# A change to a kernel

A Trainium2 kernel in Tile. Each change is traced through the code before it is run; then its result is given, and at the end why.

## The inputs

From the reference program:

~~~python
kernel_name = 'mk_adj_resnorm_d4_adj_256_1f9602'
~~~

The reference program's inputs, by name, type and shape:

~~~text
x: float32 [4096, 256]
adj: float32 [4096, 4096]
L0_gnn_W: float32 [512, 256]
L0_gnn_b: float32 [256]
L1_gnn_W1: float32 [64, 256]
L1_gnn_W2: float32 [64, 64]
L1_gnn_W3: float32 [64, 256]
L1_gnn_U1: float32 [2, 256, 256]
L1_gnn_U2: float32 [2, 256, 256]
L1_gnn_ln_g: float32 [256]
L1_gnn_ln_b: float32 [256]
L2_gnn_weight: float32 [513, 256]
L2_gnn_bias: float32 [256]
L3_gnn_W: float32 [256, 256]
L3_gnn_b: float32 [256]
~~~

## The kernel

This version passes the check below. Lines that stand in the diff are not repeated here, as marked.

~~~python
import math
from contextlib import ExitStack
import numpy as np
import concourse.bass as bass
import concourse.tile as tile
from concourse import mybir
from concourse.masks import make_identity
from concourse._compat import with_exitstack
F32 = mybir.dt.float32
I32 = mybir.dt.int32
F32R = mybir.dt.float32r
AF = mybir.ActivationFunctionType
ALU = mybir.AluOpType
AX = mybir.AxisListType
PSUM = bass.MemoryType.PSUM
DRAM = bass.MemoryType.DRAM
P = 128
D = 256
DA = 64
STEPS = 2
TOP_P = 0.9
LN_EPS = 1e-5
UPPER = -4096
BITS_HI = 0x3F800001
# ... lines 25 to 30 stand in the diff
def gnn_stack(ctx, tc, x, adjt, adjn, w0, b0, w1t, w2t, w3t, u1t, u2t, ln_g, ln_b, w2, b2, w3, b3, out):
    nc = tc.nc
    N = x.shape[0]
    NT = N // P
    LC = min(512, N)
    NLC = N // LC
    JP = min(8, NT)
    NJP = NT // JP
    J0 = min(4, NT)
    BITS_LO = int(np.array(0.09 / N, np.float32).view(np.int32))
    const = ctx.enter_context(tc.tile_pool(name="const", bufs=1))
    xpool = ctx.enter_context(tc.tile_pool(name="xpool", bufs=2))
    work = ctx.enter_context(tc.tile_pool(name="work", bufs=2))
    dram = ctx.enter_context(tc.tile_pool(name="dram", bufs=1, space=DRAM))
    ps_acc = ctx.enter_context(tc.tile_pool(name="ps_acc", bufs=2, space=PSUM))
    ps_tr = ctx.enter_context(tc.tile_pool(name="ps_tr", bufs=2, space=PSUM))
    ps_mm = ctx.enter_context(tc.tile_pool(name="ps_mm", bufs=2, space=PSUM))
    ps_lg = ctx.enter_context(tc.tile_pool(name="ps_lg", bufs=2, space=PSUM))
    keys = ExitStack()
    kT = keys.enter_context(tc.tile_pool(name="keys", bufs=1)).tile([P, N], F32, name="kT")
    ident = const.tile([P, P], F32, name="ident")
    make_identity(nc, ident)
    ones_row = const.tile([1, P], F32, name="ones_row")
    nc.vector.memset(ones_row, 1.0)
    ones_col = const.tile([P, 1], F32, name="ones_col")
    nc.vector.memset(ones_col, 1.0)
    mhalf = const.tile([P, 1], F32, name="mhalf")
    nc.vector.memset(mhalf, -0.5)
    deg1 = const.tile([P, NT], F32, name="deg1")
    rs = const.tile([P, NT], F32, name="rs")
# ... lines 61 to 69 stand in the diff
    def all_rows(t):
        return t.rearrange("(t p) d -> p t d", p=P)
    def load_w(pool, src, name):
        t = pool.tile([P, src.shape[0] // P, src.shape[1]], F32, name=name)
        nc.scalar.dma_start(t, src.rearrange("(c p) o -> p c o", p=P))
        return t
    def load_row(pool, src, name):
        t = pool.tile([1, src.shape[0]], F32, name=name)
        nc.scalar.dma_start(t, src[None, :])
        return t
    def load_bcast(pool, src, name):
        t = pool.tile([P, src.shape[0]], F32, name=name)
        nc.scalar.dma_start(t, src[None, :].to_broadcast([P, src.shape[0]]))
        return t
    def adj_piece(pool, src, it, c, tag, jp=JP, dt=F32):
        t = pool.tile([P, jp, P], dt, tag=tag, name=f"{tag}_{it}_{c}", bufs=4)
        (nc.gpsimd if dt is F32R else nc.sync).dma_start(t, src[it, :, c * jp : (c + 1) * jp, :])
        return t
    def split(pool, dst, src, tag="up"):
        up = pool.tile(list(src.shape), I32, tag=tag, name=tag, bufs=2)
        nc.vector.tensor_scalar(up, src.bitcast(I32), UPPER, None, op0=ALU.bitwise_and)
        nc.scalar.copy(dst[:, :, :D], up.bitcast(F32))
        nc.vector.tensor_sub(dst[:, :, D:], src, up.bitcast(F32))
    def adj_matmul(pool, acc, it, halves, jp, each=None):
        for c in range(NT // jp):
            a = adj_piece(pool, adjt, it, c, "adjt", jp, F32R)
            for j in range(jp):
                jt = c * jp + j
                nc.tensor.matmul(acc, a[:, j, :], halves(jt), start=(jt == 0), stop=(jt == NT - 1))
            if each is not None:
                each(c, a)
    def transposed(*srcs):
        n = 2 * len(srcs)
        ps = ps_tr.tile([P, 4, P], F32, tag="tr", name="tr")
        for s, src in enumerate(srcs):
            for c in range(2):
                nc.tensor.transpose(ps[:, 2 * s + c, :], src[:, c * P : (c + 1) * P], ident)
        t = work.tile([P, 4, P], F32, tag="xt", name="xt")
        nc.scalar.copy(t[:, :n, :], ps[:, :n, :])
        return t
    def ln_stats(t):
        st = work.tile([P, 6], F32, tag="bn6", name="bn6")
        nc.vector.bn_stats(st, t)
        mv = work.tile([P, 2], F32, tag="bn2", name="bn2")
        nc.vector.bn_aggr(mv, st)
        ve = work.tile([P, 1], F32, tag="ve", name="ve")
        nc.vector.tensor_scalar(ve, mv[:, 1:2], LN_EPS, None, op0=ALU.add)
        r = work.tile([P, 1], F32, tag="rstd", name="rstd")
        nc.gpsimd.tensor_tensor(r, ve, mhalf, op=ALU.pow)
        return mv, r
    def ln_apply(dst, t, stats):
        mv, r = stats
        nc.vector.tensor_scalar(dst, t, mv[:, 0:1], r, op0=ALU.subtract, op1=ALU.mult)
    def make_kT(n, it, xt):
        ps = ps_mm.tile([P, D], F32, tag="mm", name="k_ps")
        for c in range(2):
            nc.tensor.matmul(ps[:DA, :P], w3t_sb[:, c, :], xt[:, c, :], start=(c == 0), stop=(c == 1))
        nc.scalar.copy(kT[DA * n : DA * (n + 1), it * P : (it + 1) * P], ps[:DA, :P])
    with tc.tile_pool(name="l0", bufs=1) as l0, tc.tile_pool(name="l0w", bufs=2) as l0w:
        x0 = xpool.tile([P, NT, D], F32, tag="X", name="x0")
        x0h = l0.tile([P, NT, 2 * D], F32R, name="x0h")
        xr = all_rows(x)
        for c in range(NJP):
            s = slice(c * JP, (c + 1) * JP)
            nc.scalar.dma_start(x0[:, s, :], xr[:, s, :])
            for h in range(2):
                s = slice(c * JP + h * JP // 2, c * JP + (h + 1) * JP // 2)
                split(l0, x0h[:, s, :], x0[:, s, :])
        ones_r = l0.tile([P, 2], F32R, name="ones_r")
        nc.vector.tensor_copy(ones_r, ones_col.to_broadcast([P, 2]))
        w0_sb = load_w(l0, w0, "w0_sb")
        b0_sb = load_row(l0, b0, "b0_sb")
        w1t_sb = load_w(const, w1t, "w1t_sb")
        w3t_sb = load_w(const, w3t, "w3t_sb")
        w2t_sb = const.tile([DA, DA], F32, name="w2t_sb")
        nc.scalar.dma_start(w2t_sb, w2t)
        x1 = xpool.tile([P, NT, D], F32, tag="X", name="x1")
        def l0_main(it):
            acc = ps_acc.tile([P, 512], F32, tag="acc", name="acc")
            pn = ps_lg.tile([P, 512], F32, tag="lg", name="nef_ps")
            pd = ps_lg.tile([P, 512], F32, tag="lg", name="deg_ps")
            def products(c, a):
                b = adj_piece(l0w, adjn, it, c, "adjn", J0, F32R)
                for j in range(J0):
                    jt = c * J0 + j
                    nc.tensor.matmul(pn[:, :P], a[:, j, :], b[:, j, :], start=(jt == 0), stop=(jt == NT - 1))
                    nc.tensor.matmul(pd[:, :2], a[:, j, :], ones_r, start=(jt == 0), stop=(jt == NT - 1))
            adj_matmul(l0w, acc, it, lambda jt: x0h[:, jt, :], J0, products)
            junk = l0w.tile([P, P], F32, tag="diag", name="diag")
            nc.vector.scalar_tensor_tensor(junk, pn[:, :P], 1.0, ident, op0=ALU.mult, op1=ALU.mult,
                                           accum_out=nef[:, it : it + 1])
            deg = pd[:, 0:1]
            rd = work.tile([P, 1], F32, tag="rdeg", name="rdeg")
            nc.vector.tensor_scalar(rd, deg, 1.0, None, op0=ALU.max)
            nc.vector.reciprocal(rd, rd)
            d1 = deg1[:, it : it + 1]
            nc.vector.tensor_scalar(d1, deg, 1.0, None, op0=ALU.add)
            nc.vector.reciprocal(rs[:, it : it + 1], d1)
            nc.gpsimd.tensor_tensor(dinv[:, it : it + 1], d1, mhalf, op=ALU.pow)
            return acc, rd
        def l0_end(it, acc, rd):
            agg = work.tile([P, D], F32, tag="agg", name="agg")
            nc.scalar.activation(agg, acc[:, :D], AF.Copy, scale=rd)
            nc.vector.scalar_tensor_tensor(agg, acc[:, D:], rd, agg, op0=ALU.mult, op1=ALU.add)
            xi = x0[:, it, :]
            xt = transposed(xi, agg)
            ps = ps_mm.tile([P, D], F32, tag="mm", name="h_ps")
            for c in range(4):
                nc.tensor.matmul(ps, xt[:, c, :], w0_sb[:, c, :], start=(c == 0), stop=False)
            nc.tensor.matmul(ps, ones_row, b0_sb, start=False, stop=True)
            t = work.tile([P, D], F32, tag="t", name="t")
            nc.vector.scalar_tensor_tensor(t, ps, 0.0, xi, op0=ALU.max, op1=ALU.add)
            ln_apply(x1[:, it, :], t, ln_stats(t))
            nc.sync.dma_start(rows(x1_d, it), x1[:, it, :])
            make_kT(0, it, transposed(x1[:, it, :]))
        run = None
        for it in range(NT):
            new = l0_main(it)
            if run is not None:
                l0_end(it - 1, *run)
            run = new
        l0_end(NT - 1, *run)
    with tc.tile_pool(name="l1", bufs=1) as l1, tc.tile_pool(name="l1w", bufs=2) as l1w:
# ... lines 193 to 206 stand in the diff
            q1 = work.tile([DA, P], F32, tag="q1", name="q1")
            nc.scalar.copy(q1, ps[:DA, :P])
            ps = ps_mm.tile([P, D], F32, tag="mm", name="q_ps")
            nc.tensor.matmul(ps[:DA, :P], w2t_sb, q1, start=True, stop=True)
            qT = work.tile([P, P], F32, tag="qT", name="qT")
            nc.scalar.copy(qT[lo:hi, :], ps[:DA, :P])
            return qT[lo:hi, :]
        def logits_chunk(n, l, qT, c):
            s = slice(c * LC, (c + 1) * LC)
            pl = ps_lg.tile([P, 512], F32, tag="lg", name="lg")
# ... lines 217 to 249 stand in the diff
            nc.vector.memset(lo[:, 0:1], BITS_LO)
            nc.vector.tensor_copy(mass[id(lo)], st["z"])
            nc.vector.memset(hi[:, 0:1], BITS_HI)
            nc.vector.memset(mass[id(hi)], 0.0)
            for k in range(PROBES):
                if k == 0:
                    nc.vector.memset(pr[:, 0:1], (BITS_LO + BITS_HI) // 2)
                else:
                    a, b, c = small("pa"), small("pb"), small("pc")
                    nc.vector.tensor_sub(a, mass[id(hi)], thr)
                    nc.vector.tensor_sub(b, mass[id(lo)], mass[id(hi)])
                    nc.vector.tensor_sub(c, lo[:, 0:1], hi[:, 0:1])
                    nc.vector.reciprocal(b, b)
                    nc.vector.scalar_tensor_tensor(a, a, -AIM, b, op0=ALU.mult, op1=ALU.mult)
                    nc.vector.tensor_scalar(a, a, 0.05, None, op0=ALU.max)
                    nc.vector.scalar_tensor_tensor(a, a, 0.95, c, op0=ALU.min, op1=ALU.mult)
                    nc.vector.tensor_add(pr[:, 0:1], a, hi[:, 0:1])
                nc.vector.scalar_tensor_tensor(junk, e, pr[:, 0:1].bitcast(F32), e, op0=ALU.is_ge, op1=ALU.mult,
                                               accum_out=mass[id(pr)])
                f = small("pf", 1, I32)
                nc.vector.tensor_tensor(f, mass[id(pr)], thr, op=ALU.is_ge)
                nc.vector.copy_predicated(lo, f.to_broadcast([P, 2]), pr)
                f = small("pf", 1, I32)
                nc.vector.tensor_tensor(f, mass[id(pr)], thr, op=ALU.is_lt)
                nc.vector.copy_predicated(hi, f.to_broadcast([P, 2]), pr)
            st["base"] = mass[id(hi)]
            nc.vector.scalar_tensor_tensor(junk, e, hi[:, 0:1].bitcast(F32), e, op0=ALU.is_lt, op1=ALU.mult)
            st["cand"] = cand = small("cand", 8 * ngr)
            groups(junk, cand)
# ... lines 279 to 287 stand in the diff
                if r + 1 < rounds:
                    nc.vector.match_replace(cand, t8, cand, -3e38)
# ... lines 290 to 375 stand in the diff
            st["sc"] = sc = small("sc")
# ... lines 377 to 388 stand in the diff
                for j in range(G):
                    nc.tensor.transpose(ps[:, j, :], e[:, (g * G + j) * P : (g * G + j + 1) * P], ident)
                ats[g] = l1w.tile([P, 4, P], F32, tag="at", name="at")
                nc.scalar.copy(ats[g][:, :G, :], ps[:, :G, :])
            if st is not None:
# ... lines 394 to 408 stand in the diff
                                         stop=(jt == NT - 1))
                for f in ops.get(g, ()):
# ... lines 411 to 430 stand in the diff
            ps = ps_mm.tile([P, D], F32, tag="mm", name="z_ps")
            for c in range(4):
                u = cur["u1" if c < 2 else "u2"]
                nc.tensor.matmul(ps, xt[:, c, :], u[:, c % 2, :], start=(c == 0), stop=False)
            nc.tensor.matmul(ps, ident, res, start=False, stop=True)
            h = work.tile([P, D], F32, tag="h", name="h")
            nc.scalar.copy(h, ps)
            if n + 1 < STEPS:
# ... lines 439 to 504 stand in the diff
        for n in range(STEPS):
            if n:
                xa = xpool.tile([P, NT, D], F32, tag="X", name="xa")
                xr_d = all_rows(xa_d)
                for c in range(NJP):
                    s = slice(c * JP, (c + 1) * JP)
                    nc.sync.dma_start(xa[:, s, :], xr_d[:, s, :])
                cur["xf"], cur["xa"] = cur["xf_next"], xa
            if n + 1 < STEPS:
                cur["xf_next"] = xpool.tile([P, NT, D], F32, tag="X", name="xf_next")
            load_u(n)
            run_step(n)
    keys.close()
    with tc.tile_pool(name="l23", bufs=1) as l23:
        w2_sb = load_w(l23, w2[: 2 * D, :], "w2_sb")
        w2e_sb = load_bcast(l23, w2[2 * D, :], "w2e_sb")
        b2_sb = load_row(l23, b2, "b2_sb")
# ... lines 522 to 528 stand in the diff
            nc.sync.dma_start(x2c, x2r[:, s, :])
            split(l23, x2h[:, s, :], x2c)
        yh = [xpool.tile([P, NT // 2, 2 * D], F32R, tag="X", name=f"yh{k}") for k in range(2)]
        dinv2 = l23.tile([P, NT], F32, name="dinv2")
        nc.vector.tensor_mul(dinv2, dinv, dinv)
        def main(it, halves):
            acc = ps_acc.tile([P, 512], F32, tag="acc", name="acc")
            adj_matmul(l23, acc, it, halves, JP)
            return acc
        def l2_end(it, acc):
            nn = work.tile([P, D], F32, tag="agg", name="agg")
            nc.scalar.copy(nn, acc[:, :D])
            nc.vector.tensor_add(nn, nn, acc[:, D:])
            xi = work.tile([P, D], F32, tag="res", name="x2i")
            nc.sync.dma_start(xi, rows(x2_d, it))
            xt = transposed(xi, nn)
            ps = ps_mm.tile([P, D], F32, tag="mm", name="s_ps")
            for c in range(4):
                nc.tensor.matmul(ps, xt[:, c, :], w2_sb[:, c, :], start=(c == 0), stop=False)
            nc.tensor.matmul(ps, ones_row, b2_sb, start=False, stop=True)
            t = work.tile([P, D], F32, tag="t", name="t")
            nc.vector.scalar_tensor_tensor(t, w2e_sb, nef[:, it : it + 1], ps, op0=ALU.mult, op1=ALU.add)
            nc.vector.tensor_add(t, t, xi)
            x3 = work.tile([P, D], F32, tag="h", name="x3")
            ln_apply(x3, t, ln_stats(t))
            nc.sync.dma_start(rows(x3_d, it), x3)
            y = l23.tile([P, 1, D], F32, tag="y", name="y", bufs=2)
            nc.vector.tensor_scalar(y[:, 0, :], x3, dinv[:, it : it + 1], None, op0=ALU.mult)
            split(l23, yh[2 * it // NT][:, it % (NT // 2), None, :], y, "up1")
        def l3_end(it, acc):
            x3 = work.tile([P, D], F32, tag="res", name="x3i")
            nc.sync.dma_start(x3, rows(x3_d, it))
            a = work.tile([P, D], F32, tag="agg", name="agg")
            nc.scalar.activation(a, acc[:, :D], AF.Copy, scale=dinv[:, it : it + 1])
            nc.vector.scalar_tensor_tensor(a, acc[:, D:], dinv[:, it : it + 1], a, op0=ALU.mult, op1=ALU.add)
            nc.vector.scalar_tensor_tensor(a, x3, dinv2[:, it : it + 1], a, op0=ALU.mult, op1=ALU.add)
            xt = transposed(a)
            ps = ps_mm.tile([P, D], F32, tag="mm", name="o_ps")
            for c in range(2):
                nc.tensor.matmul(ps, xt[:, c, :], w3_sb[:, c, :], start=(c == 0), stop=False)
            nc.tensor.matmul(ps, ones_row, b3_sb, start=False, stop=True)
            t = work.tile([P, D], F32, tag="t", name="t")
            nc.vector.scalar_tensor_tensor(t, ps, 0.0, x3, op0=ALU.max, op1=ALU.add)
            o = work.tile([P, D], F32, tag="h", name="o")
            ln_apply(o, t, ln_stats(t))
            nc.sync.dma_start(rows(out, it), o)
        for halves, end in ((lambda jt: x2h[:, jt, :], l2_end), (lambda jt: yh[2 * jt // NT][:, jt % (NT // 2), :], l3_end)):
            acc = None
            for it in range(NT):
                new = main(it, halves)
                if acc is not None:
                    end(it - 1, acc)
                acc = new
            end(NT - 1, acc)
def kernel(x, adj, L0_gnn_W, L0_gnn_b, L1_gnn_W1, L1_gnn_W2, L1_gnn_W3, L1_gnn_U1, L1_gnn_U2,
# ... lines 584 to 590 stand in the diff
        "x": x,
        "adjt": blocks.transpose(0, 3, 2, 1),
        "adjn": blocks.transpose(2, 1, 0, 3),
        "w0": L0_gnn_W,
        "b0": L0_gnn_b,
        "w1t": np.asarray(L1_gnn_W1).T,
        "w2t": np.asarray(L1_gnn_W2).T,
        "w3t": np.asarray(L1_gnn_W3).T,
        "u1t": np.asarray(L1_gnn_U1).transpose(0, 2, 1),
        "u2t": np.asarray(L1_gnn_U2).transpose(0, 2, 1),
        "ln_g": L1_gnn_ln_g,
        "ln_b": L1_gnn_ln_b,
        "w2": L2_gnn_weight,
        "b2": L2_gnn_bias,
        "w3": L3_gnn_W,
        "b3": L3_gnn_b,
    }
    nc = bacc.Bacc("TRN2", target_bir_lowering=False, num_devices=1)
    arrays, args = {}, []
    for name, a in ins.items():
        a = np.ascontiguousarray(a)
        arrays[f"in_{name}"] = a
        args.append(nc.dram_tensor(f"in_{name}", a.shape, mybir.dt.from_np(a.dtype), kind="ExternalInput").ap())
    out = nc.dram_tensor("out", (n, D), F32, kind="ExternalOutput").ap()
# ... lines 615 to 618 stand in the diff
~~~

## The check

Each version is built for the chip and then run in the instruction-level simulator with its race detector on. The run must end, and the outputs must be finite and agree with the reference within bounds. A version can fail by a data race, a semaphore race, a deadlock, NaN or inf, wrong values, a read of memory that it has not written, or a refusal by the build. The simulator fills memory that was never written with NaN and refuses most reads of bytes that still belong to an earlier tile. Tile gives a tile its slot at its first write; tiles of one tag take their slots in the order in which the code first writes them, while other ready work may be reordered; a deadlock over slots is found when the kernel is built.

## Change 1, to the kernel above

~~~diff
--- before.py
+++ after.py
@@ -25,6 +25,8 @@
 ALL_BITS = 30
 NG = 16
 PROBES = 5
+LATER = 4
+PAD = 8
 AIM = 0.65
 TINY = 1e-18
 @with_exitstack
@@ -61,9 +63,11 @@
     dinv = const.tile([P, NT], F32, name="dinv")
     nef = const.tile([P, NT], F32, name="nef")
     x1_d = dram.tile([N, D], F32, name="x1_d")
-    x2_d = dram.tile([N, D], F32, name="x2_d")
+    x2_d = dram.tile([N + LATER * P, D], F32, name="x2_d")
     x3_d = dram.tile([N, D], F32, name="x3_d")
     xa_d = dram.tile([N, D], F32, name="xa_d")
+    xf_d = dram.tile([N, D], F32, name="xf_d")
+    list_d = dram.tile([(LATER + 1) * P, 1], I32, name="list_d")
     h_d = dram.tile([N, D], F32, name="h_d")
     def rows(t, it):
         return t[it * P : (it + 1) * P, :]
@@ -193,14 +197,30 @@
         g_sb = load_bcast(l1, ln_g, "g_sb")
         lb_sb = load_bcast(l1, ln_b, "lb_sb")
         cur = {}
+        ones_sq = l1.tile([P, P], F32, name="ones_sq")
+        nc.vector.memset(ones_sq, 1.0)
+        before = l1.tile([P, P], F32, name="before")
+        nc.gpsimd.affine_select(before, ones_sq, pattern=[[1, P]], compare_op=ALU.is_gt, fill=0.0, base=0,
+                                channel_multiplier=-1)
+        count8 = l1.tile([P, PAD], F32, name="count8")
+        nc.gpsimd.iota(count8, pattern=[[1, PAD]], base=0, channel_multiplier=0, allow_small_or_imprecise_dtypes=True)
+        ids = l1.tile([P, NT], I32, name="ids")
+        nc.gpsimd.iota(ids, pattern=[[P, NT]], base=0, channel_multiplier=1)
+        spare = l1.tile([P, 1], F32, name="spare")
+        nc.gpsimd.iota(spare, pattern=[[0, 1]], base=LATER * P, channel_multiplier=1, allow_small_or_imprecise_dtypes=True)
+        spare0 = l1.tile([P, 1], F32, name="spare0")
+        nc.vector.memset(spare0, 0.0)
+        blank = l1.tile([P, LATER], I32, name="blank")
+        nc.gpsimd.iota(blank, pattern=[[P, LATER]], base=N, channel_multiplier=1)
+        nc.sync.dma_start(list_d[: LATER * P, :].rearrange("(k p) o -> p (k o)", p=P), blank)
         def load_u(n):
             for name, src in (("u1", u1t), ("u2", u2t)):
                 t = l1.tile([P, 2, D], F32, tag=name, name=name)
                 nc.scalar.dma_start(t, src[n].rearrange("(c p) o -> p c o", p=P))
                 cur[name] = t
-        def query(n, i):
+        def query(n, xi):
             lo, hi = DA * n, DA * (n + 1)
-            xt = transposed(cur["xa"][:, i, :])
+            xt = transposed(xi)
             ps = ps_mm.tile([P, D], F32, tag="mm", name="q_ps")
             for c in range(2):
                 nc.tensor.matmul(ps[:DA, :P], w1t_sb[:, c, :], xt[:, c, :], start=(c == 0), stop=(c == 1))
@@ -217,33 +237,35 @@
             nc.tensor.matmul(pl[:, :LC], qT, kT[DA * n : DA * (n + 1), s], start=True, stop=True)
             nc.scalar.copy(l[:, s], pl[:, :LC])
         def new_logits():
-            return l1w.tile([P, N], F32, tag="l", name="l")
-        def small(tag, w=1, dt=F32):
-            return work.tile([P, w], dt, tag=tag, name=tag)
+            l = l1w.tile([P, N + PAD], F32, tag="e", name="e", bufs=3)
+            nc.vector.memset(l[:, N:], -1.0)
+            return l
+        def small(tag, w=1, dt=F32, bufs=2):
+            return work.tile([P, w], dt, tag=tag, name=tag, bufs=bufs)
         GW = max(N // NG, 8)
         ngr = N // GW
         def groups(src, dst):
             for g in range(ngr):
                 nc.vector.max(dst[:, 8 * g : 8 * g + 8], src[:, g * GW : (g + 1) * GW])
         def exp_rows(st):
-            st["e"] = l1w.tile([P, N], F32, tag="e", name="e")
+            e = st["e"][:, :N]
             st["z"] = z = small("z")
-            nc.scalar.activation(st["e"], st["l"], AF.Exp, bias=st["m"], scale=1.0, accum_out=z)
+            nc.scalar.activation(e, e, AF.Exp, bias=st["m"], scale=1.0, accum_out=z)
             st["thr"] = small("thr")
             nc.vector.tensor_scalar(st["thr"], z, TOP_P, None, op0=ALU.mult)
         def peak_groups(st):
             st["cand"] = cand = small("cand", 8 * ngr)
-            groups(st["l"], cand)
+            groups(st["e"], cand)
             st["m"] = m = small("m")
             nc.vector.tensor_reduce(m, cand, axis=AX.X, op=ALU.max)
             nc.vector.tensor_scalar(m, m, -1.0, None, op0=ALU.mult)
             st["base"] = None
         def peak(st):
             st["m"] = m = small("m")
-            nc.vector.tensor_reduce(m, st["l"], axis=AX.X, op=ALU.max)
+            nc.vector.tensor_reduce(m, st["e"][:, :N], axis=AX.X, op=ALU.max)
             nc.vector.tensor_scalar(m, m, -1.0, None, op0=ALU.mult)
         def bracket(st):
-            e, thr = st["e"], st["thr"]
+            e, thr = st["e"][:, :N], st["thr"]
             lo, hi, pr = small("lo", 2, I32), small("hi", 2, I32), small("pr", 2, I32)
             mass = {id(t): t[:, 1:2].bitcast(F32) for t in (lo, hi, pr)}
             junk = l1.tile([P, N], F32, tag="s", name="junk")
@@ -279,9 +301,8 @@
         def pick(st, rounds):
             cand, thr, base = st["cand"], st["thr"], st["base"]
             W = 8 * rounds
-            g8 = small("g8")
-            nc.vector.tensor_reduce(g8, cand.rearrange("p (g k) -> p g k", k=8)[:, :, 7], axis=AX.X, op=ALU.max)
-            top = small("top", W)
+            top = small("top", W + 1)
+            nc.vector.tensor_reduce(top[:, W:], cand.rearrange("p (g k) -> p g k", k=8)[:, :, 7], axis=AX.X, op=ALU.max)
             for r in range(rounds):
                 t8 = top[:, 8 * r : 8 * r + 8]
                 nc.vector.max(t8, cand)
@@ -290,86 +311,95 @@
             cs = small("cs", W + 1)
             if base is None:
                 nc.vector.memset(cs[:, 0:1], 0.0)
-                te = small("te", W)
+                te = small("te", W + 1)
                 nc.scalar.activation(te, top, AF.Exp, bias=st["m"], scale=1.0)
             else:
                 nc.vector.tensor_copy(cs[:, 0:1], base)
                 te = top
             nc.vector.memset(cs[:, W:], 3e38)
             nc.vector.tensor_tensor_scan(cs[:, 1:W], te[:, : W - 1], te[:, : W - 1], cs[:, 0:1], op0=ALU.add, op1=ALU.max)
-            last, part = small("last", W), small("part", W)
-            nc.vector.tensor_scalar(part, cs[:, :W], thr, None, op0=ALU.is_lt)
-            nc.vector.scalar_tensor_tensor(last, cs[:, 1:], thr, part, op0=ALU.is_ge, op1=ALU.mult)
+            under, part = small("under", W), small("part", W)
+            count = small("count")
+            nc.vector.tensor_scalar(under, cs[:, :W], thr, 0.0, op0=ALU.is_lt, op1=ALU.add, accum_out=count)
+            nc.vector.scalar_tensor_tensor(part, cs[:, 1:], thr, under, op0=ALU.is_ge, op1=ALU.mult)
             st["t"] = t = small("t_thr")
-            nc.vector.scalar_tensor_tensor(part, last, 1.0, top, op0=ALU.mult, op1=ALU.mult, accum_out=t)
-            bad = small("bad")
-            nc.vector.tensor_tensor(bad, g8, top[:, W - 1 : W], op=ALU.max)
+            nc.vector.scalar_tensor_tensor(part, part, 1.0, te[:, :W], op0=ALU.mult, op1=ALU.mult, accum_out=t)
+            st["left"] = left = small("left")
+            nc.vector.tensor_scalar(part, te[:, :W], t, 0.0, op0=ALU.is_ge, op1=ALU.add, accum_out=left)
+            nc.vector.tensor_sub(left, left, count)
+            st["bad"] = bad = small("bad")
+            nc.vector.tensor_tensor(bad, te[:, W - 1 : W], te[:, W:], op=ALU.max)
             nc.vector.tensor_tensor(bad, bad, t, op=ALU.is_ge)
-            if base is None:
-                nxt = small("nxt")
-                nc.vector.scalar_tensor_tensor(part[:, 1:], last[:, : W - 1], 1.0, top[:, 1:], op0=ALU.mult, op1=ALU.mult,
-                                               accum_out=nxt)
-                nc.vector.tensor_tensor(nxt, nxt, t, op=ALU.is_ge)
-                nc.vector.scalar_tensor_tensor(bad, bad, float(P), nxt, op0=ALU.mult, op1=ALU.add)
+            nc.vector.scalar_tensor_tensor(bad, left, float(PAD), bad, op0=ALU.is_gt, op1=ALU.max)
+        def flag(st):
+            pb = ps_mm.tile([P, D], F32, tag="mm", name="bad_ps")
+            if st.get("later") is None:
+                nc.tensor.matmul(pb[:1, 0:1], st["bad"], ones_col, start=True, stop=True)
             else:
-                nc.vector.tensor_scalar(bad, bad, float(P), None, op0=ALU.mult)
-            def room():
-                te_thr, r = small("t_e"), small("room")
-                nc.vector.scalar_tensor_tensor(part, last, 1.0, te, op0=ALU.mult, op1=ALU.mult, accum_out=te_thr)
-                nc.vector.scalar_tensor_tensor(part, te, te_thr, te, op0=ALU.is_gt, op1=ALU.mult, accum_out=r)
-                nc.vector.tensor_add(r, r, cs[:, 0:1])
-                nc.vector.tensor_sub(r, thr, r)
-                tp = small("tp")
-                nc.vector.tensor_scalar(tp, te_thr, 1e-30, None, op0=ALU.max)
-                nc.vector.reciprocal(tp, tp)
-                nc.vector.tensor_mul(r, r, tp)
-                return te_thr, r
-            st["room"] = room
-            pb = ps_mm.tile([P, D], F32, tag="mm", name="bad_ps")
-            nc.tensor.matmul(pb[:1, :1], bad, ones_col, start=True, stop=True)
-            st["bad"] = pb
-        def tell_apart(s, e, t, room):
-            nc.vector.tensor_scalar(room, room, 1.0, TINY, op0=ALU.add, op1=ALU.mult)
-            nc.vector.tensor_scalar(s, e, t, -TINY, op0=ALU.is_equal, op1=ALU.mult)
-            nc.vector.tensor_tensor_scan(s, s, s, room, op0=ALU.add, op1=ALU.max)
+                nc.tensor.matmul(pb[:, 0:1], ones_sq, st["bad"], start=True, stop=True)
+                nc.tensor.matmul(pb[:, 1:2], before, st["bad"], start=True, stop=True)
+            st["bad_ps"] = pb
+        def bit_by_bit(st, s):
+            e, thr, t = st["e"][:, :N], st["thr"], st["t"]
+            h, fl, room = small("mass"), small("flip", 1, I32), small("room")
+            ti = t.bitcast(I32)
+            nc.vector.memset(ti, 1 << (ALL_BITS - 1))
+            for b in range(ALL_BITS - 1, -1, -1):
+                nc.vector.scalar_tensor_tensor(s, e, t, e, op0=ALU.is_ge, op1=ALU.mult, accum_out=h)
+                nc.vector.tensor_scalar(fl, h, thr, float(1 << b), op0=ALU.is_lt, op1=ALU.mult)
+                nc.vector.scalar_tensor_tensor(ti, fl, (1 << b) >> 1, ti, op0=ALU.bitwise_or, op1=ALU.bitwise_xor)
+            nc.vector.scalar_tensor_tensor(s, e, t, e, op0=ALU.is_gt, op1=ALU.mult, accum_out=h)
+            nc.vector.tensor_sub(room, h, thr)
+            nc.vector.reciprocal(h, t)
+            nc.vector.tensor_mul(room, room, h)
+            nc.vector.tensor_scalar(s, e, t, 0.0, op0=ALU.is_equal, op1=ALU.add, accum_out=h)
+            nc.vector.tensor_add(room, room, h)
+            nc.vector.tensor_scalar(room, room, -TINY, None, op0=ALU.mult)
+            nc.vector.tensor_scalar(s, s, TINY, None, op0=ALU.mult)
+            nc.vector.tensor_tensor_scan(s, s, ones_col.to_broadcast([P, N]), room, op0=ALU.add, op1=ALU.min)
             nc.vector.scalar_tensor_tensor(s, e, t, s, op0=ALU.subtract, op1=ALU.add)
+            nc.vector.scalar_tensor_tensor(e, s, 0.0, e, op0=ALU.is_gt, op1=ALU.mult)
+            nc.vector.memset(t, 1e-37)
+            nc.vector.memset(st["left"], 0.0)
         def settle(st):
-            e, thr = st["e"], st["thr"]
-            ties = st["base"] is not None
+            e, t, left = st["e"], st["t"], st["left"]
+            later = st.get("later")
+            pb = st["bad_ps"]
             nb = work.tile([1, 1], I32, tag="nbad", name="nbad")
-            nc.vector.tensor_copy(nb, st["bad"][:1, :1])
+            if later is None:
+                nc.vector.tensor_copy(nb, pb[:1, :1])
+            else:
+                sofar = small("sofar")
+                nc.vector.tensor_add(sofar, later["base"], pb[:, 0:1])
+                nc.vector.tensor_scalar(nb, sofar[:1, :1], float(LATER * P), None, op0=ALU.is_gt)
+                slot = small("slot")
+                nc.vector.tensor_add(slot, later["base"], pb[:, 1:2])
             v = nc.vector.value_load(nb[0:1, 0:1])
             s = l1.tile([P, N], F32, tag="s", name="s")
-            h, fl = small("mass"), small("flip", 1, I32)
-            def bit_by_bit(t, room):
-                ti = t.bitcast(I32)
-                nc.vector.memset(ti, 1 << (ALL_BITS - 1))
-                for b in range(ALL_BITS - 1, -1, -1):
-                    nc.vector.scalar_tensor_tensor(s, e, t, e, op0=ALU.is_ge, op1=ALU.mult, accum_out=h)
-                    nc.vector.tensor_scalar(fl, h, thr, float(1 << b), op0=ALU.is_lt, op1=ALU.mult)
-                    nc.vector.scalar_tensor_tensor(ti, fl, (1 << b) >> 1, ti, op0=ALU.bitwise_or, op1=ALU.bitwise_xor)
-                nc.vector.scalar_tensor_tensor(s, e, t, e, op0=ALU.is_gt, op1=ALU.mult, accum_out=h)
-                nc.vector.tensor_sub(room, thr, h)
-                nc.vector.reciprocal(h, t)
-                nc.vector.tensor_mul(room, room, h)
-            if ties:
-                t, room = st["room"]()
-                with tc.If(v > P - 1):
-                    bit_by_bit(t, room)
-                tell_apart(s, e, t, room)
-            else:
-                with tc.If(v > 0):
-                    t, room = st["room"]()
-                    with tc.If(v > P - 1):
-                        bit_by_bit(t, room)
-                    tell_apart(s, e, t, room)
-                    nc.vector.scalar_tensor_tensor(e, s, 0.0, e, op0=ALU.is_ge, op1=ALU.mult)
-                    nc.vector.memset(st["t"], -3e38)
+            with tc.If(v > 0):
+                bit_by_bit(st, s)
+                if later is not None:
+                    nc.vector.memset(st["bad"], 0.0)
+                    nc.vector.tensor_copy(sofar, later["base"])
+            if later is not None:
+                it = later["tile"]
+                at = small("at", 1, I32)
+                nc.vector.tensor_sub(slot, slot, spare)
+                nc.vector.scalar_tensor_tensor(at, slot, st["bad"], spare, op0=ALU.mult, op1=ALU.add)
+                later["base"] = sofar
+                nc.gpsimd.indirect_dma_start(
+                    out=list_d, out_offset=bass.IndirectOffsetOnAxis(ap=at[:, 0:1], axis=0),
+                    in_=ids[:, it : it + 1], in_offset=None)
+            go, no, eight = small("go", PAD), small("no", PAD), small("eight", PAD)
+            nc.vector.tensor_scalar(go, count8, left, None, op0=ALU.is_lt)
+            nc.vector.tensor_scalar(no, go, -1.0, None, op0=ALU.add)
+            nc.vector.scalar_tensor_tensor(eight, go, t, no, op0=ALU.mult, op1=ALU.add)
+            nc.vector.match_replace(e, eight, e, 0.0)
             kq = small("kq", NQ)
             for c in range(NQ):
                 q = slice(c * QW, (c + 1) * QW)
-                nc.vector.scalar_tensor_tensor(e[:, q], (s if ties else st["l"])[:, q], 0.0 if ties else st["t"], e[:, q],
-                                               op0=ALU.is_ge, op1=ALU.mult, accum_out=kq[:, c : c + 1])
+                nc.vector.scalar_tensor_tensor(e[:, q], e[:, q], t, e[:, q], op0=ALU.is_ge, op1=ALU.mult,
+                                               accum_out=kq[:, c : c + 1])
             kept = small("kept")
             nc.vector.tensor_reduce(kept, kq, axis=AX.X, op=ALU.add)
             nc.vector.tensor_scalar(kept, kept, 1e-12, None, op0=ALU.max)
@@ -377,12 +407,15 @@
             nc.vector.reciprocal(sc, kept)
         NQ = 4
         QW = N // NQ
-        def pieces(n, i, st, nxt, ops):
+        def pieces(n, st, nxt, ops):
             G = LC // P
+            i = None
             if st is not None:
+                i = st["tile"]
                 e = st["e"]
                 acc_a = ps_acc.tile([P, 512], F32, tag="acc", name="acc_a")
-                acc_r = ps_acc.tile([P, 512], F32, tag="acc", name="acc_r")
+                if i is not None:
+                    acc_r = ps_acc.tile([P, 512], F32, tag="acc", name="acc_r")
             ats, adjs = {}, {}
             def turn(g):
                 ps = ps_tr.tile([P, 4, P], F32, tag="tr", name="at_ps")
@@ -394,15 +427,16 @@
                 turn(0)
             for g in range(NLC):
                 if nxt is not None:
-                    logits_chunk(n, nxt["l"], nxt["q"], g)
+                    logits_chunk(n, nxt["e"], nxt["q"], g)
                 if st is not None:
                     if g + 1 < NLC:
                         turn(g + 1)
-                    adjs[g] = adj_piece(l1w, adjt, i, g, "adjq", G)
-                    for j in range(G):
-                        jt = g * G + j
-                        nc.tensor.matmul(acc_r[:, :D], adjs[g][:, j, :], cur["xf"][:, jt, :],
-                                         start=(jt == 0), stop=False)
+                    if i is not None:
+                        adjs[g] = adj_piece(l1w, adjt, i, g, "adjq", G)
+                        for j in range(G):
+                            jt = g * G + j
+                            nc.tensor.matmul(acc_r[:, :D], adjs[g][:, j, :], cur["xf"][:, jt, :],
+                                             start=(jt == 0), stop=False)
                     for j in range(G):
                         jt = g * G + j
                         nc.tensor.matmul(acc_a[:, :D], ats[g][:, j, :], cur["xa"][:, jt, :], start=(jt == 0),
@@ -411,20 +445,34 @@
                     f()
             if st is None:
                 return
-            nc.tensor.matmul(acc_r[:, :D], ident, cur["xf"][:, i, :], start=False, stop=True)
             xa_new = work.tile([P, D], F32, tag="xa_new", name="xa_new")
+            if i is not None:
+                nc.tensor.matmul(acc_r[:, :D], ident, cur["xf"][:, i, :], start=False, stop=True)
             nc.scalar.activation(xa_new, acc_a[:, :D], AF.Copy, scale=st["sc"])
-            if n + 1 < STEPS:
-                xf_new = cur["xf_next"][:, i, :]
-                nc.sync.dma_start(rows(xa_d, i), xa_new)
+            if i is None:
+                xf_new = gathered(xf_d, st, "xf_new")
             else:
-                xf_new = work.tile([P, D], F32, tag="xf_new", name="xf_new")
-            nc.scalar.activation(xf_new, acc_r[:, :D], AF.Copy, scale=rs[:, i : i + 1])
+                if n + 1 < STEPS:
+                    xf_new = cur["xf_next"][:, i, :]
+                    nc.sync.dma_start(rows(xa_d, i), xa_new)
+                else:
+                    xf_new = work.tile([P, D], F32, tag="xf_new", name="xf_new")
+                nc.scalar.activation(xf_new, acc_r[:, :D], AF.Copy, scale=rs[:, i : i + 1])
+                if n + 1 == STEPS:
+                    nc.sync.dma_start(rows(xf_d, i), xf_new)
             st["new"] = xf_new, xa_new
-        def mix(n, i, xf_new, xa_new):
+        def gathered(src, st, tag):
+            t = work.tile([P, D], F32, tag=tag, name=tag)
+            nc.gpsimd.indirect_dma_start(
+                out=t, out_offset=None, in_=src, in_offset=bass.IndirectOffsetOnAxis(ap=st["from"][:, 0:1], axis=0))
+            return t
+        def mix(n, st, xf_new, xa_new):
             xt = transposed(xf_new, xa_new)
+            i = st["tile"]
             if n == 0:
                 res = cur["xa"][:, i, :]
+            elif i is None:
+                res = gathered(h_d, st, "res")
             else:
                 res = work.tile([P, D], F32, tag="res", name="res")
                 nc.sync.dma_start(res, rows(h_d, i))
@@ -439,66 +487,83 @@
                 nc.sync.dma_start(rows(h_d, i), h)
                 make_kT(n + 1, i, xt[:, 2:4, :])
             return h
-        def after(n, i, st):
+        def after(n, st):
+            i = st["tile"]
             def s1():
-                st["h"] = mix(n, i, *st["new"])
+                st["h"] = mix(n, st, *st["new"])
                 if n + 1 == STEPS:
-                    st["x1"] = work.tile([P, D], F32, tag="x1r", name="x1r")
-                    nc.sync.dma_start(st["x1"], rows(x1_d, i))
+                    if i is None:
+                        st["x1"] = gathered(x1_d, st, "x1r")
+                    else:
+                        st["x1"] = work.tile([P, D], F32, tag="x1r", name="x1r")
+                        nc.sync.dma_start(st["x1"], rows(x1_d, i))
             def s2():
-                st["ln"] = ln_stats(st["h"])
-            def s3():
                 h = st["h"]
-                ln_apply(h, h, st["ln"])
+                ln_apply(h, h, ln_stats(h))
                 nc.vector.tensor_mul(h, h, g_sb)
                 nc.vector.tensor_add(h, h, lb_sb)
                 nc.vector.tensor_add(h, h, st["x1"])
-                st["ln"] = ln_stats(h)
-            def s4():
-                h = st["h"]
-                ln_apply(h, h, st["ln"])
-                nc.sync.dma_start(rows(x2_d, i), h)
-            def rest():
-                s2()
-                s3()
-                s4()
-            return [s1] if n + 1 < STEPS else [s1, rest]
+                ln_apply(h, h, ln_stats(h))
+                if i is None:
+                    nc.gpsimd.indirect_dma_start(
+                        out=x2_d, out_offset=bass.IndirectOffsetOnAxis(ap=st["to"][:, 0:1], axis=0), in_=h, in_offset=None)
+                else:
+                    nc.sync.dma_start(rows(x2_d, i), h)
+            return [s1] if n + 1 < STEPS else [s1, s2]
+        def put_off(k):
+            st = {"tile": None}
+            st["to"] = to = small("to", 1, I32, LATER)
+            nc.sync.dma_start(to, list_d[k * P : (k + 1) * P, :])
+            st["from"] = fr = small("from", 1, I32, LATER)
+            nc.vector.tensor_scalar(fr, to, float(N - 1), None, op0=ALU.min)
+            st["q"] = query(n, gathered(xa_d, st, "xg"))
+            st["e"] = new_logits()
+            return st
         def run_step(n):
+            last_step = n + 1 == STEPS
+            later = {"base": spare0} if last_step else None
             tiles = {}
             last = []
-            for i in range(-2, NT):
-                st = tiles.get(i)
+            end = NT + 1 + LATER if last_step else NT
+            for i in range(-2, end):
+                st = tiles.pop(i, None)
                 cd = tiles.get(i + 1)
                 nxt = None
                 if i + 2 < NT:
-                    nxt = tiles[i + 2] = {"q": query(n, i + 2), "l": new_logits()}
+                    nxt = {"tile": i + 2, "q": query(n, cur["xa"][:, i + 2, :]), "e": new_logits()}
+                    if last_step:
+                        nxt["later"] = later
+                elif NT < i + 2 < end:
+                    nxt = put_off(i + 2 - NT - 1)
+                if nxt is not None:
+                    tiles[i + 2] = nxt
                 ops = {}
                 def at(g, f, *args):
                     ops.setdefault(g, []).append(lambda: f(*args))
-                if last:
-                    at(1, last[0])
-                if n == 0:
-                    if cd is not None:
-                        peak_groups(cd)
-                        at(1, exp_rows, cd)
-                        at(3, pick, cd, 6)
-                        at(4, settle, cd)
-                    pieces(n, i, st, nxt, ops)
+                for g, f in zip((1, 2), last):
+                    at(g, f)
+                if cd is not None and cd["tile"] is not None:
+                    if later is not None:
+                        later["tile"] = cd["tile"]
+                    peak_groups(cd)
+                    at(1, exp_rows, cd)
+                    at(2, pick, cd, 8 if last_step else 6)
+                    at(4, flag, cd)
+                    at(5, settle, cd)
+                    pieces(n, st, nxt, ops)
                 else:
                     if cd is not None:
                         bracket(cd)
-                    if last:
-                        at(2, last[1])
-                    pieces(n, i, st, nxt, ops)
+                    pieces(n, st, nxt, ops)
                     if cd is not None:
                         pick(cd, 8)
-                    if nxt is not None:
-                        peak(nxt)
-                        exp_rows(nxt)
-                    if cd is not None:
-                        settle(cd)
-                last = after(n, i, st) if st is not None else []
-                tiles.pop(i, None)
+                        flag(cd)
+                if nxt is not None and nxt["tile"] is None:
+                    peak(nxt)
+                    exp_rows(nxt)
+                if cd is not None and cd["tile"] is None:
+                    settle(cd)
+                last = after(n, st) if st is not None else []
             for f in last:
                 f()
         cur["xa"] = cur["xf"] = x1
@@ -522,7 +587,7 @@
         w3_sb = load_w(l23, w3, "w3_sb")
         b3_sb = load_row(l23, b3, "b3_sb")
         x2h = l23.tile([P, NT, 2 * D], F32R, name="x2h")
-        x2r = all_rows(x2_d)
+        x2r = all_rows(x2_d[:N, :])
         for c in range(NT // J0):
             s = slice(c * J0, (c + 1) * J0)
             x2c = l23.tile([P, J0, D], F32, tag="x2c", name="x2c", bufs=2)
@@ -584,7 +649,8 @@
            L1_gnn_ln_g, L1_gnn_ln_b, L2_gnn_weight, L2_gnn_bias, L3_gnn_W, L3_gnn_b):
     import concourse.bacc as bacc
     from concourse.bass_utils import run_bass_kernel_spmd
-    adj = np.asarray(adj)
+    x = np.asarray(x)[::-1]
+    adj = np.asarray(adj)[::-1, ::-1]
     n = adj.shape[0]
     blocks = adj.reshape(n // P, P, n // P, P)
     ins = {
@@ -615,4 +681,4 @@
     with tile.TileContext(nc) as tc:
         gnn_stack(tc, *args, out)
     r = run_bass_kernel_spmd(nc, [arrays], core_ids=[0])
-    return r.results[0]["out"]
+    return r.results[0]["out"][::-1]
~~~

### Trace

1. The hunks, in order.
 - Constants `LATER = 4` and `PAD = 8`.
 - DRAM: `x2_d` grows to N+512 rows; `xf_d` and `list_d` [640, 1] I32 are new.
 - l1 constants: `ones_sq`, `before`, `count8`, `ids`, `spare`, `spare0`, `blank`, and a DMA that fills `list_d[:512]`.
 - `query` takes a tile.
 - Tags "l" and "e" merge into one tag "e" [P, N+8] with bufs=3, and Exp runs in place.
 - `pick` is rewritten (W+1 columns, `count`, `left`, `bad`). `flag` is new, on PSUM tag "mm". `bit_by_bit` and `settle` are rewritten, with a scatter into `list_d`.
 - `pieces`, `mix` and `after` accept `tile` None; `gathered` and `put_off` are new.
 - `run_step` gains LATER + 1 extra trips in the last step.
 - x and adj are reversed on the host, and the output is reversed back.

2. Constants. Within each 128-row tile, `blank` holds N + 128k + p, and the rearranged view of `list_d[:512]` gets row 128k+p. `spare` holds 512+p, at most 639, inside 640 rows. `before` keeps 1 where j - p > 0. As lhsT it gives out[m] = the sum of bad[k] over k < m, an exclusive prefix count. The I32 iotas and the F32 ones (flagged for small values) go to GpSimd and SBUF, never PSUM.

3. Are the ops at g=4 and g=5 ever reached? `pieces` calls `ops.get(g, ())` for g < NLC. The earlier code placed `settle` at 4, so NLC is at least 5. With NT a multiple of JP=8, NLC is even, so at least 6. Trip 5 exists.

4. Slots of "e". At trip i the live tiles are i (transposed), i+1 (being selected) and i+2 (`new_logits`). The first write of i+2 is `nc.vector.memset(l[:, N:], -1.0)`, which needs the slot of i-1. The last readers of i-1 were the transposes in `pieces` of trip i-1, issued earlier and needing nothing later. No cycle. Per partition the old tags took 4N words and the new one takes 3(N+8), so the pool shrinks by nearly N words, while the additions are about 1 KiB of squares plus small columns and two 1 KiB "xg" slots.

5. Does `pick` yield the right threshold? `top[:, W:]` takes the largest eighth value of any group before `match_replace` alters `cand`. `count` sums cs[k] < thr over k = 0..W-1, the number kept including the crossing element. `cs[:, W:]` = 3e38 guarantees exactly one crossing, and `t` is te there. `left` = #(te >= t) - count, the surplus of ties. `bad` is set when te[W-1] or the eighth value reaches t, or when left > 8. If bad is 0, every value >= t is in the list. The compare of te with e needs equal Exp results for equal logits; both calls use `AF.Exp, bias=st["m"], scale=1.0`, the Trainium skill describes a per-element evaluation, and its accumulator output is a separate sum. The accumulating `tensor_scalar` forms pass 0.0 with `op1=ALU.add`, which gives a plain sum whether op1 acts per element or as the reduction.

6. Dropping ties. `go` is 1 for the first `left` of eight columns, so `eight` is t there and -1 elsewhere. Could the -1 entries harm e? Eight pad cells of -1 sit at `l[:, N:]`, while Exp writes only `[:, :N]`, which is non-negative. Thus each -1 finds a pad cell. `match_replace` removes the earliest ties; the host reversal turns these into the latest ones of the original order. Rows, columns, x and output are all reversed, so positions agree.

7. `bit_by_bit`. After the search, room = (mass above t - thr)/t + n_eq, then times -TINY. The scan adds TINY per tie and takes min with 1, so tie k is positive when k > n_eq - (thr - mass)/t. That keeps the last ceil((thr - mass)/t) ties, as wanted. Other columns have |e - t| far above N·1e-18 at thresholds of this size. e is masked, then t = 1e-37 (a normal float) and left = 0, so the common tail leaves it alone. The If contains Vector instructions only, and `s` is read only inside it.

8. `flag` in PSUM. Two matmuls with `start=True` write columns 0 and 1 of one bank. The Trainium skill says such a start clears bits of the bank but not data. Each group is a single matmul, so column 0 survives. Both run on TensorE in order, and Vector reads after both. Tag "mm" has two slots; `pb` lives from g=4 to g=5 with no other mm tile first written between. The put-off path calls `flag` after `pieces` and then `settle`, also without an intervening mm tile.

9. Slot arithmetic. Example: base 0, bad at partitions 3 and 9. Column 1 gives 0 at partition 3 and 1 at partition 9; `at` = (slot - spare)·bad + spare gives 0 and 1 there, and 512+p elsewhere. Indices are unique within one DMA, which the Trainium skill requires of scatters. On overflow (`sofar` > 512) the If solves the tile, zeroes `bad` and restores `sofar`, so all indices go to spare rows. `sofar` has two slots: the old base is last read in this settle, so the third allocation finds a free slot.

10. Does `put_off` read before the list is complete? `settle` of tile NT-1 runs at trip i = NT-2; `put_off(0)` runs at i = NT-1, since NT < i+2 = NT+1. Scatter and read both name `list_d`, so Tile orders them. `put_off` uses `n`, a variable of the enclosing `for n in range(STEPS)`, which has the right value at the call. k runs 0..3. "to" and "from" have four slots for four uses.

11. Gather sources. `xa_d` and `h_d` are filled by step 0, `x1_d` by layer 0. `xf_d` rows are written by every normal tile of the last step, the final one at i = NT-1; the first gather of it is at i = NT+1. `from` is at most N-1; `to` is at most N+511, inside the enlarged `x2_d`. The scatter into `x2_d` follows the normal row writes on the same DRAM tile, and the later read `x2_d[:N, :]` follows the scatter. Flagged rows carry finite provisional values that are replaced.

12. The gap at tile NT. At i = NT-1, `cd` is None and `st` is the last normal tile: the else branch calls `pieces` only. At i = NT, `cd` is the first put-off tile with e, z and thr already made; `st` is None, so `pieces` returns early after the ops of `last` run at 1 and 2. At i = NT+4, `st` is the fourth put-off tile, and the final loop runs its s1 and s2. "thr" has at most two live tiles (cd and nxt), matching its bufs. `acc_r` is neither made nor used when `tile` is None.

13. Weighing. No step left a fault. The riskiest new access is the scatter into `list_d` and its read back, closed by `put_off` starting only after the last settle, with both on one tracked DRAM tile. Remaining doubt: how the builder treats whole DRAM tiles in indirect DMAs, and exact equality of the two Exp results. The forecast is a pass.

Verdict before the run: it passes the check (chance of passing: 79 in 100).

### Result

The version passed the check. It also gave the right result on a Trainium2 chip.

## Why change 1 passed

A near version deadlocked:

~~~text
DeadlockException: Deadlock detected!
Tile to_32553 (needed by I-32554, InstDMACopy from kernel.py::516) is waiting for a slot of tag 'to' (without tag= or offset=, a tile's tag is its name) of pool 'work' (bufs=2); all of that tag's slots are held by to_31944, to_32184.
Tile e_32998 (needed by I-32999, InstMemset from kernel.py::241) is waiting for a slot of tag 'e' (without tag= or offset=, a tile's tag is its name) of pool 'l1w' (bufs=3); all of that tag's slots are held by e_31966, e_32206, e_32575.
If the tiles on a line above must be live at the same time, raise bufs= for their tag or give some of them another tag.
  line 681, in kernel: with tile.TileContext(nc) as tc:
~~~

From that version to this one:

~~~diff
--- before.py
+++ after.py
@@ -241,6 +241,6 @@
             nc.vector.memset(l[:, N:], -1.0)
             return l
-        def small(tag, w=1, dt=F32):
-            return work.tile([P, w], dt, tag=tag, name=tag)
+        def small(tag, w=1, dt=F32, bufs=2):
+            return work.tile([P, w], dt, tag=tag, name=tag, bufs=bufs)
         GW = max(N // NG, 8)
         ngr = N // GW
@@ -513,7 +513,7 @@
         def put_off(k):
             st = {"tile": None}
-            st["to"] = to = small("to", 1, I32)
+            st["to"] = to = small("to", 1, I32, LATER)
             nc.sync.dma_start(to, list_d[k * P : (k + 1) * P, :])
-            st["from"] = fr = small("from", 1, I32)
+            st["from"] = fr = small("from", 1, I32, LATER)
             nc.vector.tensor_scalar(fr, to, float(N - 1), None, op0=ALU.min)
             st["q"] = query(n, gathered(xa_d, st, "xg"))
~~~

The place that could most easily break is `st["to"] = to = small("to", 1, I32, LATER)`. Put-off tile k starts at trip NT-1+k, but its `to` is last read by the scatter in `s2` at trip NT+2+k. `put_off` of that trip comes before `pieces`, which runs `s2`, so at `put_off(3)` four `to` tiles are live. "from" lives until the gathers of `s1` in that trip. With `LATER = 4`, no slot is ever reused.

The near version had two slots. Its message shows `to_32553`, by position the third put-off, waiting while `to_31944` and `to_32184` hold both. Releasing the first needs `s2`, thus `acc_a` and the transposes of `turn`. Likely those cannot go ahead: their "tr" tiles are first written after the "tr" tile of the third `query`, which needs `xg`, `from` and `to_32553`. That closes a cycle. The message names the slots, not this chain. `e_32998` looks like a consequence: `e_31966`, the first put-off's, is never transposed.

The rule, Tile's first-write order within a tag, comes from the stated check, and that both slots are still held comes from the message. Both hunks together keep it.

The trace in hindsight. No step that the verdict rests on is false. One clause of step 5, "every value >= t is in the list", is too wide: for a put-off tile `bracket` keeps values at or above `hi` out of `cand`, and `base` counts them instead. Step 10 holds the deciding fact, "have four slots for four uses", recounted as k = 0 to 3 for both tags. It gives only the count: it does not follow `to` to its scatter three trips later, so it does not show that fewer slots would deadlock. Step 13 ranks the `list_d` scatter as riskiest instead. Step 3 infers NLC from where `settle` stood. Step 6's earliest-tie order for `match_replace` is a guess. The pass settles, for the tested inputs, the doubt about indirect DMAs on DRAM tiles; it agrees with equal Exp results but does not prove them, since outputs are compared within bounds. Whether the overflow If was taken is not shown.

To carry over. When a software-pipelined loop gains tiles carried across trips, count for each carried tag the trips from first write to last reader, and whether the next first write stands before that reader, then compare with `bufs`.
